# A change to a kernel

A Trainium2 kernel in raw Bass for eight cores. Each change is traced through the code before it is run; then its result is given, and at the end why.

## The inputs

The reference program's inputs, by name, type and shape, before any split over the cores:

~~~text
L0_attn_x: float32 [32, 512, 256]
L0_attn_ln_w: float32 [256]
L0_attn_ln_b: float32 [256]
L0_attn_w_xproj: float32 [256, 192]
L0_attn_w_dt: float32 [64, 256]
L0_attn_b_dt: float32 [256]
L0_attn_A_log: float32 [256, 64]
L0_attn_Dp: float32 [256]
L0_attn_w_out: float32 [256, 256]
L0_ffn_Win: float32 [256, 64]
L0_ffn_bin_: float32 [64]
L0_ffn_W1: float32 [64, 16]
L0_ffn_b1: float32 [64, 16]
L0_ffn_W2: float32 [64, 16]
L0_ffn_b2: float32 [64]
L0_ffn_Wout: float32 [64, 256]
L0_ffn_bout: float32 [256]
~~~

## The kernel

This version passes the check below. Parts that the changes do not touch are left out, as marked.

~~~python
import concourse.bass as bass
from concourse import mybir
from contextlib import ExitStack
F32 = mybir.dt.float32
BF16 = mybir.dt.bfloat16
ALU = mybir.AluOpType
ACT = mybir.ActivationFunctionType
AX = mybir.AxisListType
class Signal:
    def __init__(self, handle, per_tile, tiles):
        self.handle, self.per_tile, self.tiles = handle, per_tile, tiles
class Step:
    setup = None
    def __init__(self, r):
        self.r = r
    def of(self, signal, tile, count=None):
        per = signal.per_tile
        value = min(per * (self.r + tile) + (per if count is None else count), per * signal.tiles)
        return (signal.handle, value) if value > 0 else (self.setup.handle, 1)
def build(nc, x, per_row, x_proj, dt_proj, out_proj, bout, out, NS, M, INNER):
    TOKENS, D = x.shape
    P = 128
    H2 = D // P
    RANK = dt_proj.shape[0] - 1
    SEQ = 512
    TILES = TOKENS // P
    TC = 64
    CHUNKS = TOKENS // TC
    SEQ_TILES = SEQ // P
    G = 4
    QD = P // G
    QT = TC // G
    PARTS = 3 * H2
    TERMS = 3 * PARTS
    W = TC + 1
    UNITS = 8
    UC = P // UNITS
    NK = INNER // 2
    EPS = 1e-5
    WEIGHT_LOADS = 2
    LOAD_FIRST_DX = 4
    LEAD, LAG = 3, 2
    RING = 5
    C_RING = 4
    FIRST_STATS_X, STATS_X, NORM_X, TURN_X, SCALE_X = 0, (5, 6, 7), 2, 7, 8
    REST_U = 1
    PROJECT, B_REST, B_MIDDLE, B_LAST, SUM_DT, TAKE_T = 13, 13, 15, 15, 15, 15
    EXP_T, SUM_U, LN_U, RECIP_U, TURN_DX_FIRST, TURN_DX = 0, 1, 2, 3, 4, 9
    DX_REST, DELTA_FIRST = 9, 8
    FIRST_INPUTS = (15,15,15,15,15,15,15,15)
    Y_TURN, PLACE_C = 2, 4
    MIX, ADD_X = (13, 14), (13, 14, 15)
    LAST_Y_PARTS, LAST_Y_SUM = 2, (8, 11)
    LAST_Y, LAST_MIX, LAST_TILE = 4, 6, {7: (0, 1), 8: (2, 3), 10: (4, 5)}
    TURN_X1, COPY_X1, SUM_S, HIDDEN = 4, 4, 5, (5, 6, 7, 8)
# ... lines 56 to 58 left out
    with ctx:
        def sb(name, shape, dt=F32):
            return ctx.enter_context(nc.sbuf_tensor(name, shape, dt))
        def sig(name, per_tile=1):
            return Signal(ctx.enter_context(nc.semaphore(name)), per_tile, TILES)
        delta_dram = nc.dram_tensor("delta_parts", (TILES, PARTS, P * P), BF16, kind="Internal").ap()
        dx_dram = nc.dram_tensor("dx_parts", (TILES, PARTS, P * P), BF16, kind="Internal").ap()
        b_dram = nc.dram_tensor("b_parts", (TILES, PARTS, P * P), BF16, kind="Internal").ap()
        a_dram = nc.dram_tensor("a_parts", (1, PARTS, P * P), BF16, kind="Internal").ap()
# ... lines 68 to 97 left out
        x1_t = x1_ln[:, :].rearrange("p (h t) -> p h t", h=H2)
        hidden = sb("hidden", [P, NK, P])
        g_t = sb("g_t", [P, P])
        a_parts = hidden[:, 0:3, :].rearrange("p n t -> p (n t)").bitcast(BF16)\
                                   .rearrange("p (a h c) -> p a h c", a=3, h=H2)
        a_exp = hidden[:, 3, :].rearrange("p (h n) -> p h n", h=H2)
        y_out = sb("y_out", [P, D])
        stats = sb("stats", [P, 3, 6])
# ... lines 106 to 109 left out
        ident = sb("ident", [P, P])
        w2_diag = sb("w2_diag", [P, NK, M])
        g_bias = sb("g_bias", [P, 1])
        hidden_bias = sb("hidden_bias", [P, NK])
        def parts_of(packed, shapes):
            views, at = [], 0
            for a, b in shapes:
                views.append(packed[:, at:at + a * b].rearrange("p (a b) -> p a b", a=a))
                at += a * b
            assert at == packed.shape[1]
            return views
        per_row_sb = sb("per_row_sb", list(per_row.shape))
        A_log_sb, by_half, by_pair, b1w2, b2_bin = parts_of(
            per_row_sb, ((H2, NS), (3, H2), (3, NK), (2, INNER), (1, 2)))
        x_proj_sb = sb("x_proj_sb", list(x_proj.shape))
        wx_sb, = parts_of(x_proj_sb, ((H2, RANK + 2 * NS),))
# ... lines 126 to 129 left out
        def ps(name, shape):
            return ctx.enter_context(nc.psum_tensor(name, shape, F32))
        exponent_ps = ps("exponent_ps", [P, 1024])
        input_ps = ps("input_ps", [P, 1024])
        y_ps = ps("y_ps", [P, 512])
        tr_ps = ps("tr_ps", [P, 512])
        proj_ps = ps("proj_ps", [P, 512])
        post_ps = ps("post_ps", [P, 512])
        (per_row_loaded, weights_loaded, ident_zeroed, ident_made, rows_zeroed, a_rows_zeroed, c_zeroed,
         setup_dve, setup_act, setup_done, a_split, a_written, a_loaded, ffn_setup, ffn_biased, diag_made,
# ... lines 140 to 165 left out
        root_placed = sig("root_placed")
        x_turned = sig("x_turned")
        x_scaled = sig("x_scaled", 4)
        projected = sig("projected")
        proj_copied = sig("proj_copied", 2)
        dt_summed = sig("dt_summed")
        t_taken = sig("t_taken", 2)
        e_made = sig("e_made")
        u_made = sig("u_made")
        ln_made = sig("ln_made")
        r_made = sig("r_made")
        softplus_steps = sig("softplus_steps", 5)
        delta_cast = sig("delta_cast")
        delta_rest = sig("delta_rest", 3)
        dx_turned = sig("dx_turned")
        dx_cast = sig("dx_cast")
        dx_rest = sig("dx_rest")
        dx_last = sig("dx_last", 2)
        b_cast = sig("b_cast", 2)
        b_rest = sig("b_rest")
        b_last = sig("b_last")
        res_loaded = sig("res_loaded", 16)
        mixed = sig("mixed")
        x1_steps = sig("x1_steps", 4)
        x1_normed = sig("x1_normed", 2)
        x1_biased = sig("x1_biased")
        x1_turned = sig("x1_turned")
        x1_copied = sig("x1_copied")
        s_summed = sig("s_summed")
        hidden_made = sig("hidden_made", NK)
        g_summed = sig("g_summed")
        g_made = sig("g_made")
        f_summed = sig("f_summed")
        out_made = sig("out_made")
        out_stored = sig("out_stored", 16)
        def is_tile(j):
            return 0 <= j < TILES
        def is_chunk(c):
            return 0 <= c < CHUNKS
        def slot_before(st, k, s):
            if s > 0:
                return st, k, s - 1
            return (st, 0, UNITS - 1) if k else (Step(st.r - 1), 1, UNITS - 1)
        def first_chunk(st, k):
            return 2 * st.r + k + 1 == 0
        def first_input_ps(s):
            return exponent_ps if s % 2 == 0 else input_ps
        def last_chunk(st, k):
            return 2 * st.r + k == CHUNKS - 1
        def exponent_of(st, k, s):
            return input_ps if last_chunk(st, k) and s % 2 else exponent_ps
        def first_units(st, slot):
            return [u for u in range(UNITS) if st.r == -1 and FIRST_INPUTS[u] == slot]
        def y_slot(st, k, after):
            return UNITS * k + after if st.r < TILES or k == 0 else LAST_Y + after // 2
        def mix_slot(st, h):
            return MIX[h] if st.r < TILES else LAST_MIX
        def post_of(st, tile):
            return post_ps if st.r + tile < TILES - 1 else input_ps[:, 512:]
        def x1_of(st, tile):
            return x1 if st.r + tile < TILES - 1 else x_in
        def run_finish(finish, st, slot):
            if st.r > TILES and slot in sum(LAST_TILE.values(), ()):
                return
            finish(st, slot)
            for s in LAST_TILE.get(slot, ()) if st.r == TILES else ():
                finish(Step(TILES + 1), s)
        def run_steps(step):
            for i in range(-LEAD, TILES + LAG):
                step(Step(i))
        def every_part_thrice(dram):
            return dram.unsqueeze(1).broadcast_to([PARTS, 3, dram.shape[1]])
        def all_parts_thrice(dram):
            return dram.unsqueeze(0).broadcast_to([3, PARTS, dram.shape[1]])
        def token_group(dram, g):
            return dram[:, g * 2 * QT * P:(g + 1) * 2 * QT * P].rearrange("r (q c) -> q r c", c=P)
        def normalise(eng, st, n, src, dst, signal, tile):
            eng.wait_ge(*st.of(signal, tile, 1))
            eng.tensor_scalar(dst[:, :], src[:, :], moments[:, n, 0:1], rstd[:, n, 1:2],
                              ALU.subtract, ALU.mult).then_inc(signal.handle, 1)
        OLD = LEAD - 1
        def softplus_rest_of_u(dve, st):
            dve.wait_ge(*st.of(u_made, OLD))
            dve.wait_ge(*st.of(softplus_steps, OLD - 1, 4))
            dve.scalar_tensor_tensor(sp_c[:, :, :], sp_u[:, :, :], -1.0, sp_e[:, :, :], ALU.add, ALU.subtract)\
               .then_inc(softplus_steps.handle, 1)
        def softplus_sum(eng, st):
            eng.wait_ge(*st.of(r_made, OLD))
            eng.wait_ge(*st.of(softplus_steps, OLD, 1))
            eng.tensor_tensor(sp_c[:, :, :], sp_c[:, :, :], sp_r[:, :, :], ALU.mult).then_inc(softplus_steps.handle, 1)
            eng.wait_ge(*st.of(softplus_steps, OLD, 2))
            eng.tensor_tensor(sp_c[:, :, :], sp_ln[:, :, :], sp_c[:, :, :], ALU.subtract)\
               .then_inc(softplus_steps.handle, 1)
            eng.wait_ge(*st.of(softplus_steps, OLD, 3))
            eng.tensor_tensor(sp_t[:, :, :], sp_t[:, :, :], sp_c[:, :, :], ALU.add).then_inc(softplus_steps.handle, 1)
            eng.wait_ge(*st.of(softplus_steps, OLD, 4))
            eng.tensor_tensor(sp_e[:, :, :], sp_t[:, :, :], xn_t[:, (st.r + OLD) % 2, :, :], ALU.mult)\
               .then_inc(softplus_steps.handle, 1)
        def rest_of_delta(eng, st):
            eng.wait_ge(*st.of(delta_cast, OLD))
            eng.wait_ge(*st.of(softplus_steps, OLD))
            eng.tensor_tensor(sp_t[:, :, :], sp_t[:, :, :], delta_parts[:, 0, :, :], ALU.subtract)\
               .then_inc(delta_rest.handle, 1)
            eng.wait_ge(*st.of(delta_rest, OLD, 1))
            eng.tensor_copy(delta_parts[:, 1, :, :], sp_t[:, :, :]).then_inc(delta_rest.handle, 1)
            eng.wait_ge(*st.of(delta_rest, OLD, 2))
            eng.tensor_tensor(delta_parts[:, 2, :, :], sp_t[:, :, :], delta_parts[:, 1, :, :], ALU.subtract)\
               .then_inc(delta_rest.handle, 1)
        def rest_of_dx(eng, st):
            eng.wait_ge(*st.of(dx_rest, OLD))
            eng.tensor_copy(dx_parts[:, :, 1, :], dx_tok[:, :, :]).then_inc(dx_last.handle, 1)
            eng.wait_ge(*st.of(dx_last, OLD, 1))
            eng.tensor_tensor(dx_parts[:, :, 2, :], dx_tok[:, :, :], dx_parts[:, :, 1, :], ALU.subtract)\
               .then_inc(dx_last.handle, 1)
        def first_of_all(st):
            return st.r + OLD == 0
        def dx_slot(st):
            return TURN_DX_FIRST if first_of_all(st) else TURN_DX
        def dx_in_psum():
            return proj_ps[:, 0:D].rearrange("p (h g q) -> p h q g", h=H2, g=G)
        def by_row_groups(tokens):
            return tokens.rearrange("p h (q g) -> p h q g", g=G)
        def b_in_psum():
            return proj_ps[:, P:P + NS]
        def both_blocks(a):
            return b_parts[:, a, :, :].rearrange("p h (b c) -> p (h b) c", c=NS)[:, 0:2 * H2:3, :]
        def load_dx(queue, st, k):
            if not is_chunk(2 * st.r + 2 + k):
                return
            queue.wait_ge(*st.of(dx_written, 1))
            queue.wait_ge(*st.of(input_filled, 0, 8 * k + 8))
            for g in range(G):
                lo = (2 * g + k) * QT * P
                queue.dma_start(dx_rows[32 * g:32 * g + TERMS, k, g, :, :].rearrange("p q c -> p (q c)"),
                             all_parts_thrice(dx_dram[st.r + 1, :, lo:lo + QT * P])
                             ).then_inc(rows_loaded[k].handle, 16)
        def write_dx(queue, st):
            queue.wait_ge(*st.of(dx_last, 2))
            for g in range(G):
                queue.dma_start(token_group(dx_dram[st.r + 2], g),
                             dx_parts[g:P:G, :, :, :].rearrange("p h a c -> p (h a) c")
                             ).then_inc(dx_written.handle, 16)
# ... lines 308 to 310 left out
        def _(sp):
# ... lines 312 to 314 left out
            def write_a():
                sp.wait_ge(a_split.handle, 1)
                for h in range(H2):
                    sp.dma_start(a_dram[:, 3 * h:3 * h + 3, :].rearrange("o a (p c) -> p (o a) c", c=P),
                                 a_parts[:, :, h, :]).then_inc(a_written.handle, 16)
            def load_a():
                sp.wait_ge(a_written.handle, 16 * H2)
                sp.wait_ge(a_rows_zeroed.handle, 1)
                for g in range(G):
                    sp.dma_start(a_rows[32 * g:32 * g + TERMS, :, :].rearrange("p q c -> p (q c)"),
                                 all_parts_thrice(a_dram[0, :, g * QD * P:(g + 1) * QD * P])
                                 ).then_inc(a_loaded.handle, 16)
            def load_delta(st, k, half):
                if not is_chunk(2 * st.r + k):
                    return
                sp.wait_ge(*st.of(exponent_filled, 0, 8 * (k - 1) + 4 * (half + 1)))
                for g in range(G):
                    lo = k * P * TC + (g * QD + half * (QD // 2)) * TC
                    sp.dma_start(delta_rows[32 * g:32 * g + TERMS, half, g, :, :].rearrange("p q t -> p (q t)"),
                                 every_part_thrice(delta_dram[st.r, :, lo:lo + QD // 2 * TC])
                                 ).then_inc(delta_loaded[half].handle, 16)
            def load_b(st, k):
                if not is_chunk(2 * st.r + 2 + k):
                    return
                sp.wait_ge(*st.of(b_written, 1))
                sp.wait_ge(*st.of(input_filled, 0, 8 * k + 8))
                for g in range(G):
                    lo = (2 * g + k) * QT * P
                    sp.dma_start(b_rows[32 * g:32 * g + TERMS, k, :, :].rearrange("p q c -> p (q c)"),
                                 every_part_thrice(b_dram[st.r + 1, :, lo:lo + QT * P])
                                 ).then_inc(rows_loaded[k].handle, 16)
            def write_b(st):
                sp.wait_ge(*st.of(b_last, 2))
                for g in range(G):
                    sp.dma_start(token_group(b_dram[st.r + 2], g),
                                 b_parts[g:P:G, :, :, :].rearrange("p a h c -> p (a h) c")
                                 ).then_inc(b_written.handle, 16)
            def write_delta(st):
                sp.wait_ge(*st.of(delta_rest, 2))
                for k in range(2):
                    sp.dma_start(
                        delta_dram[st.r + 2, :, k * P * TC:(k + 1) * P * TC].rearrange("r (p t) -> p r t", t=TC),
                        delta_parts[:, :, :, k * TC:(k + 1) * TC].rearrange("p a h t -> p (a h) t")
                    ).then_inc(delta_written.handle, 16)
            def load_x(tile):
                sp.dma_start(x_in[:, :], x[tile * P:(tile + 1) * P, :]).then_inc(x_loaded.handle, 16)
            def next_x(st):
                sp.wait_ge(*st.of(normed, LEAD))
                load_x(st.r + LEAD + 1)
# ... lines 364 to 409 left out
            for written in (out_stored, b_written, delta_written, dx_written):
                sp.wait_ge(written.handle, written.per_tile * TILES)
        @block.tensor
        def _(pe):
            mm = pe.matmul
            pe.wait_ge(setup_done.handle, 1)
            def exponent(st, k, s):
                pe.wait_ge(*st.of(decay_made, 0, 8 * k + s - (1 if last_chunk(st, k) and s > 0 else 0)))
                if last_chunk(st, k) and s == 1:
                    pe.wait_ge(*st.of(input_placed, 0, UNITS))
                if st.r == 0 and k == 0 and s == 0:
                    pe.wait_ge(first_placed[0].handle, UNITS // 2)
                if s % 4 == 0:
                    pe.wait_ge(*st.of(delta_loaded[s // 4], 0, 64 * (k + 1)))
                for q in range(4 * s, 4 * s + 4):
                    last = mm(exponent_of(st, k, s)[:, (q % 4) * G * TC:(q % 4 + 1) * G * TC], a_rows[:, q, :],
                              delta_rows[:, s // 4, :, q % (QD // 2), :], start=True, stop=True)
                last.then_inc(exponent_filled.handle, 1)
            def scan_input(st, k, s):
# ... lines 429 to 433 left out
                else:
                    if 2 * st.r + k == 0 and s == 0:
                        pe.wait_ge(first_placed[1].handle, UNITS // 2)
                    pe.wait_ge(*st.of(input_placed, 0, 8 * k + s))
                if s == 0:
# ... lines 439 to 444 left out
            def last_y_sum(st, part):
# ... lines 446 to 448 left out
                pe.wait_ge(*st.of(decay_made, 0))
                pe.wait_ge(*st.of(scanned, 0, UNITS + (part + 1) * units))
                for q in range(QT):
                    for g in range(G):
# ... lines 453 to 457 left out
            def turn_y(st, k):
                pe.wait_ge(*st.of(y_copied, 0, k - 1))
                if k == 0:
                    pe.wait_ge(*st.of(t_taken, LEAD - 1))
                else:
                    pe.wait_ge(*st.of(x_scaled, LEAD))
                pe.transpose(tr_ps[:, 0:P], y_tok[:, :], ident[:, :]).then_inc(y_turned.handle, 1)
            def y_sum(st, k, s):
# ... lines 466 to 470 left out
                for n in range(2):
                    for g in range(G):
                        t = QT * g + 2 * s + n
                        last = mm(y_ps[32 * g:32 * g + 32, 0:P], c_cols[:, kp, t, :], state[:, kp, :, 1 + G * (2 * s + n) + g],
                                  start=(s == 0 and n == 0), stop=(s == UNITS - 1 and n == 1))
                if s == UNITS - 1:
                    last.then_inc(y_summed.handle, 1)
            def step(st):
# ... lines 479 to 485 left out
                for k in range(2):
                    for s in range(UNITS):
                        if is_chunk(2 * r + k):
                            exponent(st, k, s)
                        before, kb, sb = slot_before(st, k, s)
                        if is_chunk(2 * before.r + kb - 1) and before.r < TILES:
                            y_sum(before, kb, sb)
                        for part in range(LAST_Y_PARTS):
                            if UNITS * (2 * r + k) + s == LAST_Y_SUM[part] + UNITS * (CHUNKS - 1):
                                last_y_sum(Step(TILES - 1), part)
                        if is_chunk(2 * before.r + kb + 1) and not first_chunk(before, kb):
                            scan_input(before, kb, sb)
                        for c in range(2):
                            if UNITS * k + s == y_slot(st, c, Y_TURN) and is_chunk(2 * r + c - 2):
                                turn_y(st, c)
                        for unit in first_units(st, UNITS * k + s):
                            scan_input(st, 1, unit)
                        prepare(st, UNITS * k + s)
                        run_finish(finish, st, UNITS * k + s)
            def prepare(st, slot):
                r = st.r
                if slot == TURN_X and is_tile(r + LEAD):
# ... lines 508 to 513 left out
                    for h in range(H2):
                        last = mm(tr_ps[:, (2 + h) * P:(3 + h) * P], x_ln[:, h * P:(h + 1) * P], root_diag[:, :],
                                  start=True, stop=True)
                    last.then_inc(x_turned.handle, 1)
                if slot == PROJECT and is_tile(r + LEAD):
# ... lines 519 to 523 left out
                    for h in range(H2):
                        mm(proj_ps[:, 0:P], wx_sb[:, h, 0:RANK + NS], xn[:, h, :], start=(h == 0), stop=(h == H2 - 1))
                    for h in range(H2):
                        last = mm(b_in_psum(), xn[:, h, :], wx_sb[:, h, RANK + NS:RANK + 2 * NS],
                                  start=(h == 0), stop=(h == H2 - 1))
                    last.then_inc(projected.handle, 1)
                if slot == SUM_DT and is_tile(r + LEAD):
                    pe.wait_ge(*st.of(proj_copied, LEAD, 1))
                    pe.wait_ge(*st.of(z_made, 0, 0))
                    for h in range(H2):
                        last = mm(tr_ps[:, h * P:(h + 1) * P], wdt_sb[:, h * P:(h + 1) * P], dtr_t[:, :],
                                  start=True, stop=True)
                    last.then_inc(dt_summed.handle, 1)
                if is_tile(r + OLD) and slot == dx_slot(st):
                    pe.wait_ge(*st.of(softplus_steps, LEAD - 1))
                    pe.wait_ge(*st.of(proj_copied, LEAD - 1))
                    pe.wait_ge(*st.of(b_rest, LEAD - 1))
                    for h in range(H2):
                        last = pe.transpose(proj_ps[:, h * P:(h + 1) * P], sp_e[:, h, :], ident[:, :])
                    last.then_inc(dx_turned.handle, 1)
            def finish(st, slot):
                r = st.r
                for h in range(H2):
                    if slot == mix_slot(st, h) and is_tile(r - 1):
                        pe.wait_ge(*st.of(z_made, -1))
                        if r < TILES:
                            pe.wait_ge(*st.of(out_made, -2))
                        else:
                            pe.wait_ge(*st.of(decay_made, -1))
                        last = mm(post_of(st, -1)[:, 0:D], z_t[:, h, :], wout_sb[:, h, :],
                                  start=(h == 0), stop=(h == H2 - 1))
                        if h == H2 - 1:
                            last.then_inc(mixed.handle, 1)
                if not is_tile(r - 2):
                    return
                post = post_of(st, -2)
                if slot == TURN_X1:
                    pe.wait_ge(*st.of(x1_normed, -2))
                    for h in range(H2):
                        last = pe.transpose(post[:, h * P:(h + 1) * P], x1_ln[:, h * P:(h + 1) * P], ident[:, :])
                    last.then_inc(x1_turned.handle, 1)
                if slot == SUM_S:
                    pe.wait_ge(*st.of(x1_copied, -2))
                    for h in range(H2):
                        last = mm(post[:, 0:P], win_sb[:, h, :], x1_t[:, h, :], start=(h == 0), stop=(h == H2 - 1))
                    last.then_inc(s_summed.handle, 1)
                if slot in SUM_G:
                    part = NK // len(SUM_G)
                    at = SUM_G.index(slot) * part
                    pe.wait_ge(*st.of(hidden_made, -2))
                    for n in range(at, at + part):
                        half = n % 2
                        last = mm(post[half * M:(half + 1) * M, 2 * P:3 * P], w2_diag[:, n, :], hidden[:, n, :],
                                  start=(n < 2), stop=(n >= NK - 2))
                    if slot == SUM_G[-1]:
                        last.then_inc(g_summed.handle, 1)
                if slot == SUM_F:
                    pe.wait_ge(*st.of(g_made, -2))
                    mm(post[:, 0:D], g_t[:, :], fout_sb[:, 0, :], start=True, stop=True).then_inc(f_summed.handle, 1)
            run_steps(step)
        @block.scalar
        def _(act):
            act.dma_start(per_row_sb[:, :], per_row).then_inc(per_row_loaded.handle, 16)
            act.preload_act_table_set("natural_log_exp_and_others")
            act.wait_ge(per_row_loaded.handle, 16)
            act.activation(a_exp[:, :, :], A_log_sb, ACT.Exp).then_inc(setup_act.handle, 1)
            act.wait_ge(setup_done.handle, 1)
            act.wait_ge(weights_loaded.handle, 16 * WEIGHT_LOADS)
            act.dma_start(out_proj_sb[:, :], out_proj).then_inc(late_weights.handle, 16)
            act.dma_start(bout_sb[:, :], bout.to_broadcast([P, D])).then_inc(late_weights.handle, 16)
            def place_input(st, k, s, filled):
                act.wait_ge(*st.of(input_filled, 0, 8 * (k + 1) + s + 1))
                if s == UNITS - 1 and not first_chunk(st, k):
                    act.wait_ge(*st.of(carried, 0, 2 * k + 2))
                act.activation(state[:, (k + 1) % 2, :, 1 + 2 * G * s:1 + 2 * G * (s + 1)],
                               filled[:, :].rearrange("p (t d) -> p d t", t=2 * G),
                               ACT.Copy)\
                   .then_inc(first_placed[0].handle if first_chunk(st, k) else input_placed.handle, 1)
            def step(st):
                r = st.r
                for k in range(2):
                    for s in range(UNITS):
                        if is_chunk(2 * r + k):
                            act.wait_ge(*st.of(exponent_filled, 0, 8 * k + s + 1))
# ... lines 608 to 612 left out
                        if is_chunk(2 * before.r + kb + 1) and not first_chunk(before, kb):
                            place_input(before, kb, sb, input_ps)
                        slot = UNITS * k + s
                        for unit in first_units(st, slot):
                            if unit % 2 == 0:
# ... lines 618 to 629 left out
                        if slot == SUM_U and is_tile(r + LEAD - 1):
                            act.wait_ge(*st.of(e_made, LEAD - 1))
                            act.activation(sp_u[:, :, :], sp_e[:, :, :], ACT.Identity, bias=1.0)\
                               .then_inc(u_made.handle, 1)
                        if slot == LN_U and is_tile(r + LEAD - 1):
# ... lines 635 to 644 left out
            def place_c(st, k):
                if not is_chunk(2 * st.r + k):
                    return
                act.wait_ge(c_zeroed.handle, 1)
                act.wait_ge(*st.of(y_summed, 0, k - 1))
                act.wait_ge(*st.of(proj_copied, 0))
                for h in range(H2):
                    rows = slice(h * NS, (h + 1) * NS)
                    dst = c_cols[rows, k, :, :].rearrange("p (g q) c -> p g (q c)", g=G)
                    act.activation(dst[:, :, h:h + 34 * (QT - 1) + 1:34],
                                   c_t[RANK:P, st.r % C_RING, k * TC:(k + 1) * TC].rearrange("p (q g) -> p g q", g=G),
                                   ACT.Copy).then_inc(c_placed.handle, 1)
            def prepare(st, slot):
# ... lines 658 to 662 left out
                if is_tile(st.r + OLD):
                    if slot == (dx_slot(st) + 1 if first_of_all(st) else DELTA_FIRST):
                        act.wait_ge(*st.of(softplus_steps, OLD, 4))
                        act.wait_ge(*st.of(delta_written, OLD - 1))
# ... lines 667 to 674 left out
                if slot == SCALE_X:
# ... lines 676 to 678 left out
                    for h in range(H2):
                        act.activation(xn_t[:, (st.r + LEAD) % 2, h, :], tr_ps[:, (2 + h) * P:(3 + h) * P],
                                       ACT.Identity, bias=by_half[:, 1, h:h + 1], scale=by_half[:, 0, h:h + 1])\
                           .then_inc(x_scaled.handle, 1)
                    for h in range(H2):
                        act.activation(xd_t[:, (st.r + LEAD) % RING, h, :], tr_ps[:, h * P:(h + 1) * P],
                                       ACT.Copy, scale=by_half[:, 2, h:h + 1]).then_inc(x_scaled.handle, 1)
                if slot == PROJECT:
                    act.wait_ge(*st.of(projected, LEAD))
                    act.activation(dtr_t[0:RANK, :], proj_ps[0:RANK, 0:P], ACT.Copy).then_inc(proj_copied.handle, 1)
                    act.wait_ge(*st.of(c_placed, LEAD - C_RING))
                    act.activation(c_t[RANK:P, (st.r + LEAD) % C_RING, :], proj_ps[RANK:P, 0:P], ACT.Copy)\
                       .then_inc(proj_copied.handle, 1)
                    act.wait_ge(*st.of(b_written, LEAD - 1))
                    act.activation(both_blocks(0), b_in_psum().unsqueeze(1).broadcast_to([P, H2, NS]), ACT.Copy)\
                       .then_inc(b_cast.handle, 1)
                if slot == (B_MIDDLE if st.r >= 0 else PROJECT + 1):
                    act.wait_ge(*st.of(b_rest, LEAD))
                    act.activation(both_blocks(1), b_tok[:, :].unsqueeze(1).broadcast_to([P, H2, NS]), ACT.Copy)\
                       .then_inc(b_cast.handle, 1)
            def feed_forward(st, slot):
                if not is_tile(st.r - 2):
                    return
                post = post_of(st, -2)
                if slot == COPY_X1:
                    act.wait_ge(*st.of(x1_turned, -2))
                    act.activation(x1_t[:, :, :], post[:, 0:D].rearrange("p (h t) -> p h t", h=H2), ACT.Copy)\
                       .then_inc(x1_copied.handle, 1)
                if slot == BIAS_G:
                    act.wait_ge(*st.of(g_summed, -2))
                    act.activation(g_t[:, :], post[:, 2 * P:3 * P], ACT.Identity, bias=g_bias[:, 0:1])\
                       .then_inc(g_made.handle, 1)
                if slot not in HIDDEN:
                    return
                part = NK // len(HIDDEN)
                at = HIDDEN.index(slot) * part
                act.wait_ge(ffn_biased.handle, 1)
                act.wait_ge(a_written.handle, 16 * H2)
                act.wait_ge(*st.of(s_summed, -2))
                act.wait_ge(*st.of(g_summed, -3))
                for n in range(at, at + part):
                    act.activation(hidden[:, n, :], post[:, 0:P], ACT.Relu, bias=hidden_bias[:, n:n + 1],
                                   scale=by_pair[:, 0, n:n + 1]).then_inc(hidden_made.handle, 1)
            run_steps(step)
        @block.vector
        def _(dve):
            def made(signal):
                count = [0]
                def then(op):
                    count[0] += 1
                    op.then_inc(signal.handle, 1)
                    dve.wait_ge(signal.handle, count[0])
                return then
            then = made(setup_dve)
            dve.memset(hidden[:, 0:3, :], 0.0)
            dve.memset(b_parts[:, :, :, :].rearrange("p a h c -> p (a h c)").bitcast(F32), 0.0)
            dve.memset(dtr_t[RANK:RANK + 1, :], 1.0)
            dve.memset(g_bias[M:P, :], 0.0)
            then(dve.memset(minus_half[:, :], -0.5))
            dve.memset(a_rows[:, :, :].rearrange("p q c -> p (q c)").bitcast(F32), 0.0)\
               .then_inc(a_rows_zeroed.handle, 1)
            dve.wait_ge(ident_made.handle, 1)
            dve.engine_nop().then_inc(setup_done.handle, 1)
            def split_a():
                dve.wait_ge(setup_act.handle, 1)
                rest = a_exp[:, :, :]
                then(dve.tensor_scalar(rest, rest, -1.0, None, ALU.mult))
                for a in range(3):
                    for h in range(H2):
                        part = a_parts[:, a, h, h * NS:(h + 1) * NS]
                        then(dve.tensor_copy(part, a_exp[:, h, :]))
                        if a < 2:
                            then(dve.tensor_tensor(a_exp[:, h, :], a_exp[:, h, :], part, ALU.subtract))
                dve.engine_nop().then_inc(a_split.handle, 1)
            def ffn_constants():
                then = made(ffn_setup)
                then(dve.tensor_scalar(hidden_bias[:, :], by_pair[:, 0, :], b2_bin[:, 0, 1:2], None, ALU.mult))
                then(dve.tensor_tensor(hidden_bias[:, :], hidden_bias[:, :], by_pair[:, 1, :], ALU.add))
                then(dve.tensor_copy(g_bias[0:M, :], b2_bin[0:M, 0, 0:1]))
                dve.engine_nop().then_inc(ffn_biased.handle, 1)
            def step(st):
                r = st.r
                for k in range(2):
                    for s in range(UNITS):
                        for c in range(2):
                            if UNITS * k + s == y_slot(st, c, 0) and is_chunk(2 * r + c - 2):
                                copy_y(st, c)
                        if is_chunk(2 * r + k):
                            dve.wait_ge(*st.of(decay_made, 0, 8 * k + s + 1))
                            if s == 0:
                                for placed in first_placed if 2 * r + k == 0 else ():
                                    dve.wait_ge(placed.handle, UNITS // 2)
                                dve.wait_ge(*st.of(input_placed, 0, 8 * k))
                            if s % 4 == 0:
                                dve.wait_ge(*st.of(carried, 0, 2 * k + 1 + s // 4))
                            stretch = state[:, k, UC * s:UC * (s + 1), :].rearrange("p d t -> p (d t)")
                            dve.tensor_tensor_scan(stretch, decay[:, s % 4, :, :].rearrange("p d t -> p (d t)"),
                                                   stretch, 0.0, ALU.mult, ALU.add).then_inc(scanned.handle, 1)
                        for c in range(2):
                            if UNITS * k + s == y_slot(st, c, Y_TURN + 1) and is_chunk(2 * r + c - 2):
                                make_z(st, c)
                        prepare(st, UNITS * k + s)
                        run_finish(finish, st, UNITS * k + s)
                if r == -2:
                    ffn_constants()
            def copy_y(st, k):
                dve.wait_ge(*st.of(y_summed, 0, k - 1))
                dve.wait_ge(*st.of(y_turned, 0, k - 2))
                sums = y_ps if 2 * st.r + k - 2 < CHUNKS - 1 else input_ps
                dve.tensor_copy(y_tok[:, :].rearrange("p (g q) -> p g q", g=G),
                                sums[:, 0:P].rearrange("p (q g) -> p g q", g=G)).then_inc(y_copied.handle, 1)
            def place_first(s):
                dve.wait_ge(input_filled.handle, s + 1)
                dve.tensor_copy(state[:, 0, :, 1 + 2 * G * s:1 + 2 * G * (s + 1)],
                                first_input_ps(s)[:, :].rearrange("p (t d) -> p d t", t=2 * G)
                                ).then_inc(first_placed[1].handle, 1)
            def make_z(st, k):
                dve.wait_ge(*st.of(y_turned, 0, k - 1))
                dve.wait_ge(*st.of(mixed, -2))
                tokens = slice(k * TC, (k + 1) * TC)
                dve.tensor_tensor(z_t[:, :, tokens].rearrange("p h (q g) -> p h q g", g=G),
                                  tr_ps[:, 0:P].rearrange("p (g q h) -> p h q g", g=G, h=H2),
                                  xd_t[:, (st.r - 1) % RING, :, tokens].rearrange("p h (q g) -> p h q g", g=G),
                                  ALU.add).then_inc(z_made.handle, 1)
            def prepare(st, slot):
                r = st.r
# ... lines 805 to 809 left out
                if is_tile(r + OLD):
                    if slot == (LN_U if r < 0 else REST_U):
                        softplus_rest_of_u(dve, st)
                    if r < 0 and slot == RECIP_U:
                        softplus_sum(dve, st)
                if is_tile(r + OLD) and slot == (dx_slot(st) + 1 if first_of_all(st) else DX_REST):
                    dve.wait_ge(*st.of(dx_cast, OLD))
                    dve.wait_ge(*st.of(dx_last, OLD - 1))
# ... lines 818 to 830 left out
                if slot == NORM_X:
                    dve.wait_ge(*st.of(rstd_made, LEAD))
                    dve.wait_ge(*st.of(x_turned, LEAD - 1))
                    dve.scalar_tensor_tensor(x_ln[:, :], x_in[:, :], moments[:, 0, 0:1],
                                             rstd[:, 1, 0:1].broadcast_to([P, D]), ALU.subtract, ALU.mult)\
                       .then_inc(normed.handle, 1)
                if slot == (B_REST if r >= 0 else PROJECT):
                    dve.wait_ge(*st.of(b_cast, LEAD, 1))
                    dve.wait_ge(*st.of(b_last, LEAD - 1))
                    dve.tensor_tensor(b_tok[:, :], b_in_psum(), b_parts[:, 0, 0, 0:NS], ALU.subtract)\
                       .then_inc(b_rest.handle, 1)
                if slot == (B_LAST if r >= 0 else PROJECT + 1):
                    dve.wait_ge(*st.of(b_cast, LEAD))
                    dve.wait_ge(*st.of(b_rest, LEAD))
                    dve.tensor_tensor(both_blocks(2), b_tok[:, :].unsqueeze(1).broadcast_to([P, H2, NS]),
                                      both_blocks(1), ALU.subtract).then_inc(b_last.handle, 1)
            def stats_of_x(st, tile, part):
                if part == 0:
                    dve.wait_ge(*st.of(x_loaded, tile))
                    dve.bn_stats(stats[:, 0, :], x_in[:, :]).then_inc(stats_made.handle, 1)
                if part == 1:
                    dve.wait_ge(*st.of(stats_made, tile, 1))
                    dve.bn_aggr(moments[:, 0, :], stats[:, 0, :]).then_inc(stats_made.handle, 1)
                    dve.wait_ge(*st.of(stats_made, tile, 2))
                    dve.tensor_scalar(rstd[:, 0, 0:1], moments[:, 0, 1:2], EPS, None, ALU.add)\
                       .then_inc(stats_made.handle, 1)
                if part == 2:
                    dve.wait_ge(*st.of(stats_made, tile, 3))
                    dve.reciprocal(x_rec[:, :], rstd[:, 0, 0:1]).then_inc(stats_made.handle, 1)
                    dve.wait_ge(*st.of(stats_made, tile, 4))
                    dve.tensor_scalar(rstd[:, 0, 1:2], x_rec[:, :], moments[:, 0, 1:2], EPS, ALU.mult, ALU.add)\
                       .then_inc(stats_made.handle, 1)
            def add_x(st, part):
                if part == 0:
                    dve.wait_ge(*st.of(mixed, -1))
                    dve.wait_ge(*st.of(res_loaded, -1))
                    dve.tensor_tensor(x1_of(st, -1)[:, :], post_of(st, -1)[:, 0:D], x_res[:, :], ALU.add)\
                       .then_inc(x1_steps.handle, 1)
                if part == 1:
                    dve.wait_ge(*st.of(x1_steps, -1, 1))
                    dve.bn_stats(stats[:, 2, :], x1_of(st, -1)[:, :]).then_inc(x1_steps.handle, 1)
                if part == 2:
                    dve.wait_ge(*st.of(x1_steps, -1, 2))
                    dve.bn_aggr(moments[:, 2, :], stats[:, 2, :]).then_inc(x1_steps.handle, 1)
                    dve.wait_ge(*st.of(x1_steps, -1, 3))
                    dve.tensor_scalar(rstd[:, 2, 0:1], moments[:, 2, 1:2], EPS, None, ALU.add)\
                       .then_inc(x1_steps.handle, 1)
            def finish(st, slot):
                r = st.r
                for part in range(3):
                    if slot == (ADD_X[part] if r < TILES else LAST_MIX) and is_tile(r - 1):
                        add_x(st, part)
                if not is_tile(r - 2):
                    return
                post, x1_tile = post_of(st, -2), x1_of(st, -2)
                if slot == 0 and r >= TILES:
                    normalise(dve, st, 2, x1_tile, x1_ln, x1_normed, -2)
                if slot == ADD_X1:
                    dve.wait_ge(*st.of(f_summed, -2))
                    dve.wait_ge(*st.of(x1_biased, -2))
                    dve.wait_ge(*st.of(out_stored, -3))
                    dve.tensor_tensor(y_out[:, :], post[:, 0:D], x1_tile[:, :], ALU.add).then_inc(out_made.handle, 1)
            run_steps(step)
        @block.gpsimd
        def _(pool):
            pool.memset(ident[:, :], 0.0).then_inc(ident_zeroed.handle, 1)
            pool.wait_ge(ident_zeroed.handle, 1)
            pool.affine_select(out=ident[:, :], in_=ident[:, :], compare_op=ALU.not_equal, fill=1.0, base=0,
                               pattern=[[-1, P]], channel_multiplier=1).then_inc(ident_made.handle, 1)
            for half in range(2):
                pool.memset(state[:, 0, 64 * half:64 * (half + 1), 0], 0.0).then_inc(carried.handle, 1)
            pool.memset(decay[:, :, :, 0], 0.0)
            pool.memset(b_rows[:, :, :, :].rearrange("p k q c -> p (k q c)").bitcast(F32), 0.0)
            pool.wait_ge(setup_done.handle, 1)
            def carry(st, k, half):
                c = 2 * st.r + k
                if not (is_chunk(c) and is_chunk(c + 1)):
                    return
                ch = slice(64 * half, 64 * (half + 1))
                pool.wait_ge(*st.of(scanned, 0, 8 * k + 4 * (half + 1)))
                dst = state[:, (k + 1) % 2, ch, 0]
                if k == 1 and st.r % SEQ_TILES == SEQ_TILES - 1:
                    pool.memset(dst, 0.0).then_inc(carried.handle, 1)
                else:
                    pool.tensor_copy(dst, state[:, k, ch, W - 1]).then_inc(carried.handle, 1)
            def w2_diagonals():
                last = w2_diag[:, NK - 1, :]
                pool.tensor_tensor(last, ident[:, 0:M], ident[:, M:2 * M], ALU.add).then_inc(diag_made.handle, 1)
                pool.wait_ge(diag_made.handle, 1)
                for n in range(NK):
                    op = pool.tensor_scalar(w2_diag[:, n, :], last, by_pair[:, 2, n:n + 1], None, ALU.mult)
                op.then_inc(ffn_ready.handle, 1)
            def zero(z, signal):
                z = z.bitcast(F32)
                for at in range(0, z.shape[1], 1024):
                    last = pool.memset(z[:, at:at + 1024], 0.0)
                last.then_inc(signal.handle, 1)
            def root_of_x(st, tile):
                pool.wait_ge(*st.of(stats_made, tile))
                pool.tensor_tensor(rstd[:, 1, :], rstd[:, 0, :], minus_half[:, :], ALU.pow)\
                    .then_inc(rstd_made.handle, 1)
                pool.wait_ge(*st.of(rstd_made, tile))
                pool.wait_ge(*st.of(x_turned, tile - 1))
                pool.tensor_scalar(root_diag[:, :], ident[:, :], rstd[:, 1, 1:2], None, ALU.mult)\
                    .then_inc(root_placed.handle, 1)
            def step(st):
# ... lines 937 to 939 left out
                if is_tile(r - 2):
                    pool.wait_ge(*st.of(x1_steps, -2))
                    pool.wait_ge(*st.of(s_summed, -3))
                    pool.tensor_tensor(rstd[:, 2, 1:2], rstd[:, 2, 0:1], minus_half[:, 0:1], ALU.pow)\
                        .then_inc(x1_normed.handle, 1)
                    if r < TILES:
                        normalise(pool, st, 2, x1, x1_ln, x1_normed, -2)
                if new and r <= 0:
# ... lines 948 to 950 left out
                if r == -LEAD + 1:
                    zero(delta_rows[:, :, :, :, :].rearrange("p k g q t -> p (k g q t)"), rows_zeroed)
                    for k in range(2):
                        for at in range(0, TC, TC // 2):
                            last = pool.memset(c_cols[:, k, at:at + TC // 2, :], 0.0)
                    last.then_inc(c_zeroed.handle, 1)
                    w2_diagonals()
# ... lines 958 to 965 left out
                if is_tile(r - 2):
                    pool.wait_ge(*st.of(x1_normed, -2))
                    x1_tile = x1_of(st, -2)
                    pool.tensor_tensor(x1_tile[:, :], x1_tile[:, :], bout_sb[:, :], ALU.add)\
                        .then_inc(x1_biased.handle, 1)
                if old:
# ... lines 972 to 977 left out
def kernel(L0_attn_x, L0_attn_ln_w, L0_attn_ln_b, L0_attn_w_xproj, L0_attn_w_dt, L0_attn_b_dt, L0_attn_A_log,
# ... lines 979 to 983 left out
    def halves(v):
        return np.asarray(v).reshape(2, 128).T
    def inner_pairs(v):
        m, inner = v.shape
        return np.asarray(v).reshape(m, inner // 2, 2).transpose(2, 0, 1)
# ... lines 989 to 991 left out
    (D, NS), (M, INNER), RANK = A_log.shape, W2.shape, np.asarray(L0_attn_w_dt).shape[0]
    def by_rows(w):
        w = np.asarray(w)
        return w.reshape(2, 128, -1).transpose(1, 0, 2).reshape(128, -1)
    def twice(w):
        return np.concatenate([w, w])
    def doubled(w):
        w = np.asarray(w).reshape(2, 128, 1, -1).transpose(1, 0, 2, 3)
        return np.concatenate([w, w], axis=2).reshape(128, -1)
# ... lines 1001 to 1020 left out
    args = [nc.dram_tensor(name, v.shape, mybir.dt.from_np(v.dtype), kind="ExternalInput").ap()
            for name, v in inputs[0].items()]
    args.append(nc.dram_tensor("out", x_cores[0].shape, F32, kind="ExternalOutput").ap())
# ... lines 1024 to 1027 left out
~~~

## The check

Each version is built for the chip and then run in the instruction-level simulator with its race detector on. The run must end, and the outputs must be finite and agree with the reference within bounds. A version can fail by a data race, a semaphore race, a deadlock, NaN or inf, wrong values, a read of memory that it has not written, or a refusal by the build. The simulator fills memory that was never written with NaN and refuses most reads of bytes that still belong to an earlier tile. The race detector takes semaphore waits and drains, with what follows from them, as order. Queue order serves between TensorE's matmuls and transposes, except in the row-tile case below; on another engine it does not order a compute instruction's write after an earlier compute instruction's read, whatever the distance. It also counts as data races, when nothing orders them, two engines on one PSUM bank and 32-partition quadrant, reads included; two matmuls from different row tiles of one tiling mode into one bank and quadrant; and two Pool instructions in which different Q7 cores both read or both write the same 16 partitions, the cores being counted from each operand's start partition. A wait on an engine's compute instruction covers its earlier compute instructions. Most reads of SBUF or PSUM bytes last written under another tensor's name are refused, padding included.

## Change 1, to the kernel above

~~~diff
--- before.py
+++ after.py
@@ -193,6 +193,8 @@
         x1_copied = sig("x1_copied")
         s_summed = sig("s_summed")
         hidden_made = sig("hidden_made", NK)
+        late_hidden = sig("late_hidden", 0)
+        late_steps = sig("late_steps", 0)
         g_summed = sig("g_summed")
         g_made = sig("g_made")
         f_summed = sig("f_summed")
@@ -224,6 +226,8 @@
             return post_ps if st.r + tile < TILES - 1 else input_ps[:, 512:]
         def x1_of(st, tile):
             return x1 if st.r + tile < TILES - 1 else x_in
+        def add_slot(r, part):
+            return LAST_MIX if r == TILES else ADD_X[part] if r < TILES - 1 else ADD_X[0] + (part > 0)
         def run_finish(finish, st, slot):
             if st.r > TILES and slot in sum(LAST_TILE.values(), ()):
                 return
@@ -557,7 +561,7 @@
                 if not is_tile(r - 2):
                     return
                 post = post_of(st, -2)
-                if slot == TURN_X1:
+                if slot == (TURN_X1 if r != TILES else LAST_Y_SUM[1] - UNITS - 1):
                     pe.wait_ge(*st.of(x1_normed, -2))
                     for h in range(H2):
                         last = pe.transpose(post[:, h * P:(h + 1) * P], x1_ln[:, h * P:(h + 1) * P], ident[:, :])
@@ -570,8 +574,12 @@
                 if slot in SUM_G:
                     part = NK // len(SUM_G)
                     at = SUM_G.index(slot) * part
-                    pe.wait_ge(*st.of(hidden_made, -2))
+                    if r <= TILES:
+                        pe.wait_ge(*st.of(hidden_made, -2))
                     for n in range(at, at + part):
+                        if r > TILES:
+                            unit_made = late_hidden if n % 2 else hidden_made
+                            pe.wait_ge(unit_made.handle, n // 2 + 1 + (0 if n % 2 else NK * (TILES - 1)))
                         half = n % 2
                         last = mm(post[half * M:(half + 1) * M, 2 * P:3 * P], w2_diag[:, n, :], hidden[:, n, :],
                                   start=(n < 2), stop=(n >= NK - 2))
@@ -717,6 +725,8 @@
                 act.wait_ge(*st.of(s_summed, -2))
                 act.wait_ge(*st.of(g_summed, -3))
                 for n in range(at, at + part):
+                    if st.r > TILES and n % 2:
+                        continue
                     act.activation(hidden[:, n, :], post[:, 0:P], ACT.Relu, bias=hidden_bias[:, n:n + 1],
                                    scale=by_pair[:, 0, n:n + 1]).then_inc(hidden_made.handle, 1)
             run_steps(step)
@@ -875,16 +885,30 @@
                     dve.wait_ge(*st.of(x1_steps, -1, 3))
                     dve.tensor_scalar(rstd[:, 2, 0:1], moments[:, 2, 1:2], EPS, None, ALU.add)\
                        .then_inc(x1_steps.handle, 1)
+            def late_units(st, post, units):
+                dve.wait_ge(*st.of(s_summed, -2))
+                dve.wait_ge(*st.of(g_summed, -3))
+                for n in units:
+                    dve.tensor_scalar(hidden[:, n, :], post[:, 0:P], by_pair[:, 0, n:n + 1], hidden_bias[:, n:n + 1],
+                                      ALU.mult, ALU.add).then_inc(late_steps.handle, 1)
+                for n in units:
+                    dve.wait_ge(late_steps.handle, n // 2 + 1)
+                    dve.tensor_scalar(hidden[:, n, :], hidden[:, n, :], 0.0, None, ALU.max)\
+                       .then_inc(late_hidden.handle, 1)
             def finish(st, slot):
                 r = st.r
                 for part in range(3):
-                    if slot == (ADD_X[part] if r < TILES else LAST_MIX) and is_tile(r - 1):
+                    if slot == (add_slot(r, part)) and is_tile(r - 1):
                         add_x(st, part)
                 if not is_tile(r - 2):
                     return
                 post, x1_tile = post_of(st, -2), x1_of(st, -2)
                 if slot == 0 and r >= TILES:
                     normalise(dve, st, 2, x1_tile, x1_ln, x1_normed, -2)
+                if r > TILES and slot in HIDDEN:
+                    part = NK // len(HIDDEN)
+                    at = HIDDEN.index(slot) * part
+                    late_units(st, post, [n for n in range(at, at + part) if n % 2])
                 if slot == ADD_X1:
                     dve.wait_ge(*st.of(f_summed, -2))
                     dve.wait_ge(*st.of(x1_biased, -2))
~~~

### Trace

1. The diff, hunk by hunk.
   - New semaphores `late_hidden` and `late_steps`, both with `per_tile` 0.
   - `add_slot` chooses the DVE slots of `add_x`: at r = TILES-1 the slots are 13, 14, 14 instead of 13, 14, 15.
   - In PE `finish`, `TURN_X1` at r = TILES moves from slot 4 to `LAST_Y_SUM[1] - UNITS - 1` = 11 - 8 - 1 = 2. It writes `post`.
   - PE `SUM_G` for r > TILES waits per unit on `hidden_made` (even n) or `late_hidden` (odd n).
   - ACT `feed_forward` skips odd n when r > TILES.
   - DVE gets `late_units`, which reads `post[:, 0:P]` and writes `hidden[:, n, :]` for odd n. It also gets the new `add_slot` test and a call at the `HIDDEN` slots when r > TILES.

2. Can the zero `per_tile` break a wait? `of` is never called on the two signals; only `.handle` is used. `sig` builds `Signal(..., 0, TILES)` without division. Closed.

3. `add_slot` at r = TILES-1: does the chain keep its order? `for part in range(3)` calls part 1 and then part 2 in slot 14. Part 1's `bn_stats` follows a wait on `x1_steps` 1, part 2's `bn_aggr` follows a wait on 2, and the add follows a wait on 3. Each value comes from an earlier DVE instruction, so neither order nor progress is lost. For r < TILES-1 and r = TILES the slots are the old ones.

4. The moved `TURN_X1`: can PE wait for ever at slot 2 of step TILES? It waits `x1_normed` of tile TILES-2 in full, which is 2 increments.
   - The first is Pool's `pow`, after all four `x1_steps`. The last of those is issued at DVE step TILES-1, slot 14.
   - The second is DVE's `normalise` at slot 0 of step TILES. Before it, at slot 0, stands `copy_y`, which waits `y_summed` of chunk 2·TILES-2. PE issues that sum at slot 0 of step TILES, because `slot_before` gives (TILES-1, 1, 7).
   
   PE therefore reaches slot 2 having issued what DVE needs. `last_y_sum` falls at slots 8-8 = 0 and 11-8 = 3, so the turn sits between its parts. The body of `last_y_sum` is partly left out. The turn's target is `post_of(Step(TILES), -2)` = `post_ps`, since TILES-2 < TILES-1. The earlier reader of that bank is part 0 of `add_x`, which `x1_steps` and so `x1_normed` cover. No fault appears in the printed lines.

5. Counts for PE's per-unit waits. Earlier tiles give `hidden_made` NK each, so the last tile starts from NK·(TILES-1). Even n = 0, 2, 4 wait for base+1, base+2, base+3, which are ACT's even units in issue order. Odd n = 1, 3 wait `late_hidden` 1, 2. DVE produces these across the `HIDDEN` slots in the order of n. `late_steps` likewise reaches n//2+1 after the multiply of unit n. For the last odd unit n = NK-1 the wait is NK/2, the number of odd units. Only DVE increments either new semaphore. No semaphore fault here.

6. Does `late_units` stall DVE? It runs only at r = TILES+1. Slot 5 is replayed in step TILES at slot 10 through `LAST_TILE`; slots 6, 7 and 8 run in step TILES+1. The waits are `s_summed` of tile TILES-1, which PE issues in the same replay (slot 5), and `g_summed` of tile TILES-2. ACT's `feed_forward` has these two waits for the same tile. The constants `SUM_G`, `SUM_F` and `ADD_X1` are not printed, so the exact slot of that `g_summed` is open. Nothing printed makes PE need a later DVE result to reach it.

7. Operands of `late_units`. DVE `tensor_scalar` takes one PSUM tensor and two fp32 `[P, 1]` pointer scalars, `by_pair[:, 0, n:n+1]` and `hidden_bias[:, n:n+1]`. The output is SBUF. The Trainium skill's PSUM page lets VectorE read PSUM and limits it to one tensor input from there, so the form is legal. `hidden_bias` was written by DVE in `ffn_constants` at r = -2, with waits. The old contents of `hidden` were read by the previous `SUM_G`, covered by `g_summed`. The second pass reads `hidden[:, n, :]` after `late_steps`.

8. Which bank does `late_units` read, and who else is on it? At r = TILES+1, `post_of(st, -2)` tests TILES-1 < TILES-1, which is false, so `post` is `input_ps[:, 512:]`. `input_ps` is `[P, 1024]` fp32, or 4 KiB per partition; columns 512 to 1023 are 2 KiB, exactly one bank. DVE reads its columns 0 to 127 on all 128 partitions.

   ACT in the same tile still runs `act.activation(hidden[:, n, :], post[:, 0:P], ACT.Relu, ...)` for even n. Before it stand `ffn_biased`, `a_written`, `s_summed` of tile TILES-1 and `g_summed` of tile TILES-2.

   Is there an order between ACT's unit 0 and DVE's unit 1? Both become free on the same `s_summed`. `late_units` waits on nothing from ACT's `hidden_made`, and `feed_forward` waits on neither `late_steps` nor `late_hidden`. Queue order on two different engines supplies nothing. Two engines therefore read one bank in all four quadrants with no order. The Trainium skill's PSUM page says that ScalarE and VectorE reads against each other collide as well, and the check counts reads. This is a data race, whatever timing the schedule gives.

9. PE's `SUM_G` on the same bank. Its output is `post[half * M:(half + 1) * M, 2 * P:3 * P]`, in the bank of step 8. Before the change PE waited for all `hidden_made` of the tile, so every ACT read of `post[:, 0:P]` was finished. For r > TILES the wait before n = 0 is base+1 only. ACT may then still read the bank for n = 2 and DVE for n = 1, while the matmul writes. The partition halves do not help, since the readers span all partitions. This is a second conflict, between PE and ACT or DVE; how early the matmul is issued depends on `SUM_G`, which is not printed, but the wait itself does not cover the later reads.

10. Weighing. The moved transpose, the add slots and the semaphore counts hold as far as the printed lines show. The unordered ACT and DVE reads of `input_ps[:, 512:]` do not depend on any hidden constant; the early `SUM_G` write adds to them. Values would probably be right in a simulator without the detector, but the race detector reports the bank conflict. The forecast is a data race on a PSUM bank, met in the last tile's hidden units.

Verdict before the run: it fails with a data race (chance of passing: 3 in 100).

### Result

The version failed with a data race.

~~~text
PsumBankConflict: PSUM bank conflict (core 0): DVE READ(input_ps) and the earlier Activation READ(input_ps) both use PSUM bank 3, partitions 0-31, and nothing orders them: the earlier instruction is Activation instruction #992 and engine DVE is only synchronized with Activation instructions through #991.
Prior Instruction I-8755 : ACT Activation wait:S[g_summed]>=15 out=[dt.float32@hidden_set:[[1024, 128], [1, 128]]] in=[dt.float32@input_ps_set+512:[[1024, 128], [1, 128]], dt.float32@hidden_bias_set:[[8, 128], [1, 1]], dt.float32@per_row_sb_set+134:[[192, 128], [1, 1]], 0] func=ActivationFunctionType.Relu  update:S[hidden_made]++1
Current Instruction I-10260 : DVE TensorScalarPtr wait:S[g_summed]>=15 out=[dt.float32@hidden_set+128:[[1024, 128], [1, 128]]] in=[dt.float32@input_ps_set+512:[[1024, 128], [1, 128]], dt.float32@per_row_sb_set+135:[[192, 128], [1, 1]], dt.float32@hidden_bias_set+1:[[8, 128], [1, 1]]] op0=AluOpType.mult reverse0=False op1=AluOpType.add reverse1=False apply_transpose=False is_tensor_scalar_addr=False is_scalar_tensor_tensor=False is_tensor_tensor_scan=False negate_second_output=False  update:S[late_steps]++1
~~~

## Trying a fix

Step 8 found this fault: Activation #992 is the last tile's first even `Relu` unit, I-10260 the first DVE multiply of `late_units`, and bank 3 is `input_ps[:, 512:]`. The repair here separates the banks, including the `SUM_G` write that step 9 found there.

~~~diff
--- before.py
+++ after.py
@@ -225,4 +225,6 @@
         def post_of(st, tile):
             return post_ps if st.r + tile < TILES - 1 else input_ps[:, 512:]
+        def g_sum_of(st, tile):
+            return post_ps if st.r + tile < TILES - 1 else y_ps
         def x1_of(st, tile):
             return x1 if st.r + tile < TILES - 1 else x_in
@@ -569,4 +571,7 @@
                 if slot == SUM_S:
                     pe.wait_ge(*st.of(x1_copied, -2))
+                    if r > TILES:
+                        for h in range(H2):
+                            mm(proj_ps[:, 0:P], win_sb[:, h, :], x1_t[:, h, :], start=(h == 0), stop=(h == H2 - 1))
                     for h in range(H2):
                         last = mm(post[:, 0:P], win_sb[:, h, :], x1_t[:, h, :], start=(h == 0), stop=(h == H2 - 1))
@@ -582,5 +587,5 @@
                             pe.wait_ge(unit_made.handle, n // 2 + 1 + (0 if n % 2 else NK * (TILES - 1)))
                         half = n % 2
-                        last = mm(post[half * M:(half + 1) * M, 2 * P:3 * P], w2_diag[:, n, :], hidden[:, n, :],
+                        last = mm(g_sum_of(st, -2)[half * M:(half + 1) * M, 2 * P:3 * P], w2_diag[:, n, :], hidden[:, n, :],
                                   start=(n < 2), stop=(n >= NK - 2))
                     if slot == SUM_G[-1]:
@@ -715,5 +720,5 @@
                 if slot == BIAS_G:
                     act.wait_ge(*st.of(g_summed, -2))
-                    act.activation(g_t[:, :], post[:, 2 * P:3 * P], ACT.Identity, bias=g_bias[:, 0:1])\
+                    act.activation(g_t[:, :], g_sum_of(st, -2)[:, 2 * P:3 * P], ACT.Identity, bias=g_bias[:, 0:1])\
                        .then_inc(g_made.handle, 1)
                 if slot not in HIDDEN:
@@ -890,5 +895,5 @@
                 dve.wait_ge(*st.of(g_summed, -3))
                 for n in units:
-                    dve.tensor_scalar(hidden[:, n, :], post[:, 0:P], by_pair[:, 0, n:n + 1], hidden_bias[:, n:n + 1],
+                    dve.tensor_scalar(hidden[:, n, :], proj_ps[:, 0:P], by_pair[:, 0, n:n + 1], hidden_bias[:, n:n + 1],
                                       ALU.mult, ALU.add).then_inc(late_steps.handle, 1)
                 for n in units:
~~~

ACT reads S from `input_ps[:, 512:]`, DVE reads its copy from `proj_ps`, and `SUM_G` fills `y_ps`, so no two share a bank. `s_summed` covers both copies, and `g_made` covers ACT's reads before `SUM_F`. Earlier readers of `proj_ps` and `y_ps` precede through `dx_last` and `y_copied`. No semaphore count changes and no PSUM is added. The risk is a left-out late use of either bank. Chance of passing: 87 in 100.

The patched version passed the check.

The run confirms that the printed conflict is gone and no other shows; it was not run on a chip. The patch cures the fault and keeps the split of the units and the per-unit waits. It gives up PE work: `H2` more matmuls for the last tile. No run shows step 9's conflict; it rests on the printed waits. That earlier accesses to `proj_ps` are ordered rests partly on left-out lines.

## Why change 1 failed

The rule that decides the case comes from the check's terms: two engines on one PSUM bank and quadrant need an order between them, reads included. Before the change ACT alone read the last tile's sums for its hidden units, and PE's wait for all of `hidden_made` held the next matmul into that bank until those reads were done.

The Trainium skill's PSUM page says such reads go wrong on a chip if they overlap. ScalarE-read against VectorE-read raised the collision error on 20/20 executes, and colliding readers mostly get wrong data. Both reads become free on the same sums, so overlap is likely; not run on a chip.

The trace in hindsight. Step 8 decided the case, and the report printed its pair. The printed `>=15` fits `g_summed` of tile TILES-2 for 16 tiles.

Step 9's second conflict was not reported, since the report names only the first pair. The patched version has no such write: for the last tile `g_sum_of` sends that product to `y_ps`, where `BIAS_G` reads it. The next PE write to `input_ps[:, 512:]` is `SUM_F`, after `g_made`, which ACT issues after its Relu reads.

Step 4 left the body of `last_y_sum` open and step 6 the slots of `SUM_G`, `SUM_F` and `ADD_X1`. The passing run shows no fault there, with the moved transpose and `add_slot` still in place.

To carry over. When a change splits work over one PSUM result between ScalarE and VectorE, check that the two engines' reads are ordered, or that they go to different banks or quadrants, because two reads collide too. When a whole-batch wait becomes a per-unit one, check that the matmul it releases does not write a bank and quadrant that the later units still read.
